# A change to a kernel

A Trainium2 kernel in raw Bass. Each change is traced through the code before it is run; then its result is given, and at the end why.

## The inputs

From the reference program:

~~~python
kernel_name = 'mk_adj_resnorm_d1_adj_r2_3b1262'
_drawn_inputs = setup_inputs
def setup_inputs(seed: int=0):
    np.random.seed(seed)
    _w = jnp.asarray
    def _rec_inputs():
        import jax
        import jax.numpy as jnp
        _gk = jax.random.key(seed)
        x = -0.0002928 + 1 * jax.random.normal(jax.random.fold_in(_gk, 1), (16, 512, 256), jnp.float32)
        _w = (1.0 + jnp.arange(512, dtype=jnp.float32)) ** (-0.5)
        _w = _w / _w.mean()
        _pij = jnp.clip(0.015625 * _w[:, None] * _w[None, :], 0.0, 1.0)
        _a = jax.random.uniform(jax.random.fold_in(_gk, 2), (16, 512, 512)) < _pij
        _a = jnp.logical_or(_a, jnp.swapaxes(_a, -1, -2))
        _a = jnp.logical_or(_a, jnp.eye(512, dtype=bool))
        _af = _a.astype(jnp.float32)
        _af = _af * jax.random.uniform(jax.random.fold_in(_gk, 3), (16, 512, 512), jnp.float32, 0.05, 1)
        adj = _af
        return (x, adj)
    x, adj = _rec_inputs()
    def _L0_gnn_setup():
        import jax, jax.numpy as jnp
        import numpy as np
        B, N, DIN, DOUT, K = (4, 1024, 256, 256, 3)
        key = jax.random.key(seed)
        ks = jax.random.split(key, 8)
        X = jax.random.normal(ks[0], (B, N, DIN), dtype=jnp.float32)
        A = jax.random.uniform(ks[1], (B, N, N), dtype=jnp.float32)
        Wv = jax.random.normal(ks[2], (DIN, DOUT), dtype=jnp.float32) * 0.02
        bv = jax.random.normal(ks[3], (DOUT,), dtype=jnp.float32) * 0.02
        aw = jax.random.normal(ks[4], (2 * DOUT, 1), dtype=jnp.float32) * 0.05
        ab = jax.random.normal(ks[5], (1,), dtype=jnp.float32) * 0.05
        Wk = jax.random.normal(ks[6], (K, DIN, DOUT), dtype=jnp.float32) * 0.02
        bk = jax.random.normal(ks[7], (K, DOUT), dtype=jnp.float32) * 0.02
        return {'X': X, 'A': A, 'Wv': Wv, 'bv': bv, 'aw': aw, 'ab': ab, 'Wk': Wk, 'bk': bk}
    _L0_gnn_all = _L0_gnn_setup()
    _L0_gnn_in = {k: v for k, v in _L0_gnn_all.items() if k in ('Wv', 'bv', 'aw', 'ab', 'Wk', 'bk')}
    del _L0_gnn_all
    return {'x': x, 'adj': adj, 'L0_gnn_Wv': _L0_gnn_in['Wv'], 'L0_gnn_bv': _L0_gnn_in['bv'], 'L0_gnn_aw': _L0_gnn_in['aw'], 'L0_gnn_ab': _L0_gnn_in['ab'], 'L0_gnn_Wk': _L0_gnn_in['Wk'], 'L0_gnn_bk': _L0_gnn_in['bk']}
def setup_inputs(seed=0):
    import zlib
    import numpy as np
    out = dict(_drawn_inputs(seed))
    spreads = {}
    factors = {'L0_gnn_Wv': 4.355, 'L0_gnn_bv': 23.591, 'L0_gnn_aw': 4.428}
    for name, (base, spread) in spreads.items():
        noise = np.random.default_rng([zlib.crc32(name.encode()), seed]).standard_normal(out[name].shape)
        drawn = base * np.exp(spread * noise) if base else spread * noise
        out[name] = jnp.asarray(drawn.astype(out[name].dtype))
    for name, factor in factors.items():
        out[name] = (out[name] * factor).astype(out[name].dtype)
    return out
~~~

## The kernel

This version passes the check below. Parts that the changes do not touch are left out, as marked.

~~~python
from contextlib import ExitStack
import concourse.bass as bass
from concourse import mybir
ALU = mybir.AluOpType
ACT = mybir.ActivationFunctionType
F32 = mybir.dt.float32
F32R = mybir.dt.float32r
P = 128
ROWSUM_EPS = 1e-12
LN_EPS = 1e-5
PAR = 2
WARM_UP = 4, 5
def build(nc, xT, adjT, x, WvT, a_bv, ab, Wk, bk, out):
    G, N, D = x.shape
    NB = N // P
    KB = D // P
    STEPS = Wk.shape[0]
    assert NB == 4 and KB == 2 and STEPS == 3 and G % 2 == 0
    WA = 2 * D
    WB = D + 2
    SJ, SI = D, D + 1
    U1 = D + 2
    PAIR = NB // 2
    HALF = N // 2
# ... lines 25 to 28 left out
    def done(g4, n):
        return g4 + n
    with ExitStack() as ctx:
        def sb(name, shape, dt=F32):
            return ctx.enter_context(nc.sbuf_tensor(name, shape, dt))
        def ps(name, shape):
            return ctx.enter_context(nc.psum_tensor(name, shape, F32))
        def sem(name):
            return ctx.enter_context(nc.semaphore(name))
# ... lines 38 to 40 left out
        wvT = sb("wvT", [P, KB, D])
        a_bv_sb = sb("a_bv_sb", [P, KB, 3])
        bk_ab = sb("bk_ab", [STEPS, D + 2])
        ones = sb("ones", [P, P])
        bias_row = sb("bias_row", [P, WB])
        ident = sb("ident", [P, P])
        xT_in = [sb(f"xT_in{u}", [P, KB, N]) for u in range(PAR)]
        adj_in = [sb(f"adj_in{u}", [P, NB, N]) for u in range(PAR)]
        x_in = [sb(f"x_in{u}", [P, NB, D]) for u in range(PAR)]
        xT_hi = [sb(f"xT_hi{u}", [P, KB, N], F32R) for u in range(PAR)]
        xT_lo = [sb(f"xT_lo{u}", [P, KB, N], F32R) for u in range(PAR)]
        g0s = [sb(f"g0s{u}", [P, NB, WB]) for u in range(PAR)]
        g1 = [sb(f"g1_{u}", [P, NB, D]) for u in range(PAR)]
        factors = [sb(f"factors{u}", [P, NB, 2]) for u in range(PAR)]
        g2_hi = [sb(f"g2_hi{u}", [P, NB, U1], F32R) for u in range(PAR)]
        g2_lo = [sb(f"g2_lo{u}", [P, NB, D], F32R) for u in range(PAR)]
        alpha = sb("alpha", [P, NB, N])
        al_hi = [sb(f"al_hi{u}", [P, NB, N], F32R) for u in range(PAR)]
        al_lo = [sb(f"al_lo{u}", [P, NB, N], F32R) for u in range(PAR)]
        denom = sb("denom", [P, NB])
        rcp = [sb(f"rcp{u}", [P, NB]) for u in range(PAR)]
# ... lines 62 to 70 left out
        var_eps = sb("var_eps", [P, NB])
        minus_mean = sb("minus_mean", [P, NB])
        rstd = sb("rstd", [P, NB])
        shift = sb("shift", [P, NB])
        res = [sb(f"res{u}", [P, NB, D]) for u in range(PAR)]
        ps_a = ps("ps_a", [P, 2, WA])
        ps_b = ps("ps_b", [P, 512])
        ps_z = ps("ps_z", [P, N])
        ps_u = ps("ps_u", [P, NB, 512])
        w_loaded = sem("w_loaded")
        w12_loaded = sem("w12_loaded")
        v_loaded = sem("v_loaded")
        x0_loaded = sem("x0_loaded")
        rows_loaded = sem("rows_loaded")
# ... lines 85 to 92 left out
        setup = sem("setup")
# ... lines 94 to 96 left out
        x_split = sem("x_split")
        wa_done = sem("wa_done")
        wb_done = sem("wb_done")
        g1_ready = sem("g1_ready")
        g2_ready = sem("g2_ready")
        g0s_ready = sem("g0s_ready")
        z_done = sem("z_done")
        factors_done = sem("factors_done")
        ones_ready = sem("ones_ready")
        exp_done = sem("exp_done")
        alpha_done = sem("alpha_done")
        alh_ready = sem("alh_ready")
        al_ready = sem("al_ready")
        t1_done = sem("t1_done")
# ... lines 111 to 122 left out
        norm_ready = sem("norm_ready")
# ... lines 124 to 127 left out
        LOOPED = 4 * (G - 2)
        @block.sync
        def _(sp):
            def load_xT(q, u, first=False):
                if not first:
                    sp.wait_ge(x_split, done(8 * q + 4 * u, -4))
                sp.dma_start(xT_in[u][:, :, :], xT_of[q, u]).then_inc(xT_loaded[u], 16)
            def load_adj(q, u, first=False):
                if not first:
                    sp.wait_ge(alpha_done, done(8 * q + 4 * u, -4))
                sp.dma_start(adj_in[u][:, :, :], adjT_of[q, u]).then_inc(adj_loaded[u], 16)
            def load_x(q, u, first=False):
                if not first:
                    sp.wait_ge(y_done, done(8 * q + 4 * u, -4))
                sp.dma_start(x_in[u][:, :, :].rearrange("p b d -> p (b d)"), x_of[q, u]).then_inc(x_loaded[u], 16)
            sp.dma_start(wvT[:, :, :], WvT).then_inc(v_loaded, 16)
            sp.dma_start(w_raw[:, :, WA:WA + D], Wk[0].rearrange("(k p) n -> p k n", p=P)).then_inc(w_loaded, 16)
            sp.dma_start(bk_ab[:, 0:D], bk).then_inc(rows_loaded, 16)
# ... lines 146 to 176 left out
        def _(pool):
            nc.gpsimd.memset(bk_ab[:, D:D + 2], 0.0).then_inc(zeroed, 1)
            nc.gpsimd.memset(ident[:, :], 0.0).then_inc(zeroed, 1)
            nc.gpsimd.memset(ones[:, :], 1.0)
            pool.wait_ge(zeroed, 2)
            nc.gpsimd.affine_select(out=ident[:, :], in_=ident[:, :], compare_op=ALU.not_equal, fill=1.0, base=0,
                                    pattern=[[-1, P]], channel_multiplier=1).then_inc(ident_ready, 1)
            nc.gpsimd.memset(minus_half[:, :], -0.5).then_inc(zeroed, 1)
            for u in range(PAR):
                nc.gpsimd.memset(g2_hi[u][:, :, D:U1].bitcast(F32), 1.0).then_inc(ones_ready, 1)
            pool.wait_ge(zeroed, 3)
            for g4, u in ((4, 1), (8, 0)):
                pool.wait_ge(xh_ready, done(g4, 4))
                pool.wait_ge(x_split, g4)
                if g4 >= 8:
                    pool.wait_ge(wa_done, done(g4, -4))
                nc.gpsimd.tensor_tensor(xT_lo[u][:, :, :], xT_in[u][:, :, :], xT_hi[u][:, :, :].bitcast(F32),
                                        ALU.subtract).then_inc(x_split, 4)
            def mean(g4, half):
                rows = slice(2 * half, 2 * half + 2)
                pool.wait_ge(y_done, done(g4, 2 * half + 2))
                if half == 0 and (not isinstance(g4, int) or g4 > 0):
                    pool.wait_ge(norm_ready, g4)
                nc.gpsimd.tensor_scalar(minus_mean[:, rows], y_sum[:, rows], -1.0 / D, None, ALU.mult)\
                    .then_inc(mean_done, 2)
            def norm(g4, half):
                rows = slice(2 * half, 2 * half + 2)
                n = done(g4, 2 * half + 2)
                pool.wait_ge(dev_done, n)
                nc.gpsimd.tensor_scalar(var_eps[:, rows], dev_sum[:, rows], 1.0 / D, LN_EPS, ALU.mult, ALU.add)\
                    .then_inc(eps_done, 2)
                if half == 0 and (not isinstance(g4, int) or g4 > 0):
                    pool.wait_ge(res_ready, g4)
                pool.wait_ge(eps_done, n)
                nc.gpsimd.tensor_tensor(rstd[:, rows], var_eps[:, rows], minus_half[:, :], ALU.pow)\
                    .then_inc(rstd_done, 2)
                pool.wait_ge(mean_done, n)
                pool.wait_ge(rstd_done, n)
                nc.gpsimd.tensor_tensor(shift[:, rows], minus_mean[:, rows], rstd[:, rows], ALU.mult)\
                    .then_inc(norm_ready, 2)
            def both(g4):
                mean(g4, 0)
                mean(g4, 1)
                norm(g4, 0)
                norm(g4, 1)
            both(0)
            with pool.Fori(4, 4 * G - 4, 4) as g4:
                both(g4)
            norm(4 * G - 4, 0)
            norm(4 * G - 4, 1)
        @block.tensor
        def _(pe):
            def products_a(g4, u, blocks):
                for b in blocks:
                    if b >= 2 or not isinstance(g4, int) or g4 >= 4:
                        pe.wait_ge(g2_ready, done(g4, b - 1))
                    rows = slice(b * P, (b + 1) * P)
                    for k in range(KB):
                        bank = ps_a[:, b % 2, :]
                        nc.tensor.matmul(bank, xT_hi[u][:, k, rows], w_hi[:, k, 0:WA], start=k == 0, stop=False)
                        nc.tensor.matmul(bank, xT_hi[u][:, k, rows], w_lo[:, k, 0:WA], start=False, stop=False)
                        end = nc.tensor.matmul(bank, xT_lo[u][:, k, rows], w_hi[:, k, 0:WA], start=False,
                                               stop=k == KB - 1)
                    end.then_inc(wa_done, 1)
            def products_b(g4, u, b, start=False):
                if isinstance(g4, int) and g4 == 0 and b % 2 == 0:
                    pe.wait_ge(x_split, done(g4, b + 2))
                elif b == 0:
                    pe.wait_ge(x_split, done(g4, 4))
                if not start:
                    pe.wait_ge(g0s_ready, done(g4, b))
                elif g4 > 0:
                    pe.wait_ge(g0s_ready, done(g4, b - 3))
                rows = slice(b * P, (b + 1) * P)
                bank = ps_u[:, b, 0:WB] if start else ps_b[:, 0:WB]
                for k in range(KB):
                    cols = slice(WA, WA + WB)
                    nc.tensor.matmul(bank, xT_hi[u][:, k, rows], w_hi[:, k, cols], start=k == 0, stop=False)
                    nc.tensor.matmul(bank, xT_hi[u][:, k, rows], w_lo[:, k, cols], start=False, stop=False)
                    end = nc.tensor.matmul(bank, xT_lo[u][:, k, rows], w_hi[:, k, cols], start=False,
                                           stop=k == KB - 1)
                end.then_inc(wb_done, 1)
            def spread_si(g4, u):
                pe.wait_ge(g0s_ready, done(g4, 4))
                if not isinstance(g4, int) or g4 > 0:
                    pe.wait_ge(exp_done, g4)
                for b in range(NB):
                    end = nc.tensor.transpose(ps_z[:, b * P:(b + 1) * P],
                                              g0s[u][:, b, SI:SI + 1].to_broadcast([P, P]), ident[:, :])
                end.then_inc(z_done, 4)
            def apply_1(g4, u, b, after_first=False, sources=range(NB)):
                if sources[0] == 0:
                    if after_first:
                        pe.wait_ge(v_done, done(g4, b - 3))
                    elif not isinstance(g4, int) or g4 > 0:
                        pe.wait_ge(h_done, done(g4, b - 3))
                    else:
                        pe.wait_ge(g0s_ready, done(4, b + 1))
                cols = slice(b * P, (b + 1) * P)
                for j in sources:
                    if b == 0 and j % 2 == 0:
                        pe.wait_ge(al_ready, done(g4, j + 2))
                        pe.wait_ge(g2_ready, done(g4, j + 2))
                    nc.tensor.matmul(ps_u[:, b, 0:U1], al_hi[u][:, j, cols], g2_hi[u][:, j, :], start=j == 0,
                                     stop=False)
                    nc.tensor.matmul(ps_u[:, b, 0:D], al_hi[u][:, j, cols], g2_lo[u][:, j, :], start=False,
                                     stop=False)
                    end = nc.tensor.matmul(ps_u[:, b, 0:U1], al_lo[u][:, j, cols], g2_hi[u][:, j, :], start=False,
                                           stop=j == NB - 1)
                if NB - 1 in sources:
                    end.then_inc(t1_done, 1)
            def apply_2(g4, u, b, sources=range(NB), bank=None):
                pe.wait_ge(v_ready, done(g4, max(sources) + 1))
                bank = ps_u[:, b, 0:D] if bank is None else bank
                cols = slice(b * P, (b + 1) * P)
                for j in sources:
                    nc.tensor.matmul(bank, al_hi[u][:, j, cols], v_hi[u][:, j, :], start=j == 0, stop=False)
                    nc.tensor.matmul(bank, al_hi[u][:, j, cols], v_lo[u][:, j, :], start=False, stop=False)
                    end = nc.tensor.matmul(bank, al_lo[u][:, j, cols], v_hi[u][:, j, :], start=False,
                                           stop=j == NB - 1)
                if NB - 1 in sources:
                    end.then_inc(t2_done, 1)
            ALL = range(NB)
            def warm_up(products):
                for _ in range(products):
                    nc.tensor.matmul(ps_a[:, 0, 0:P], ident[:, :], ident[:, :], start=True, stop=True)
            pe.wait_ge(ident_ready, 1)
            warm_up(WARM_UP[0])
            pe.wait_ge(v_loaded, 32)
            for k in range(KB):
                for e in range(KB):
                    end = nc.tensor.matmul(ps_z[:, 2 * k:2 * k + 2], wvT[:, e, k * P:(k + 1) * P], a_bv_sb[:, e, 0:2],
                                           start=e == 0, stop=e == KB - 1)
            end.then_inc(score_done, 1)
            warm_up(WARM_UP[1])
            pe.wait_ge(w_ready, 1)
            products_b(0, 0, 0, start=True)
            products_b(0, 0, 1, start=True)
            pe.wait_ge(rows_loaded, 32)
            nc.tensor.matmul(ps_b[:, 0:D + 2], ones[0:STEPS, :], bk_ab[:, :], start=True, stop=False)
            for e in range(KB):
                end = nc.tensor.matmul(ps_b[:, D:D + 2], a_bv_sb[:, e, 2:3].to_broadcast([P, P]), a_bv_sb[:, e, 0:2],
                                       start=False, stop=e == KB - 1)
            end.then_inc(bias_done, 1)
            products_b(0, 0, 2, start=True)
            products_b(0, 0, 3, start=True)
            pe.wait_ge(w_ready, 2)
            products_a(0, 0, [0])
            spread_si(0, 0)
            products_a(0, 0, ALL[1:3])
            products_b(4, 1, 0, start=True)
            products_b(4, 1, 1, start=True)
            products_a(0, 0, ALL[3:])
            products_b(4, 1, 2, start=True)
            products_b(4, 1, 3, start=True)
            pe.wait_ge(ones_ready, 2)
            for b in ALL:
                apply_1(0, 0, b, sources=ALL[:2])
            spread_si(4, 1)
            products_a(4, 1, [0])
            for b in ALL:
                apply_1(0, 0, b, sources=ALL[2:])
            with pe.Fori(0, LOOPED, 8) as pair4:
                for u in range(PAR):
                    g4 = pair4 + 4 * u
                    products_a(g4 + 4, 1 - u, ALL[1:3])
                    products_b(g4 + 8, u, 0)
                    products_a(g4 + 4, 1 - u, ALL[3:])
                    apply_2(g4, u, 0)
                    apply_2(g4, u, 1)
                    apply_2(g4, u, 2)
                    products_b(g4 + 8, u, 1)
                    apply_2(g4, u, 3)
                    products_b(g4 + 8, u, 2)
                    apply_1(g4 + 4, 1 - u, 0)
                    products_b(g4 + 8, u, 3)
                    apply_1(g4 + 4, 1 - u, 1)
                    spread_si(g4 + 8, u)
                    apply_1(g4 + 4, 1 - u, 2)
                    products_a(g4 + 8, u, [0])
                    apply_1(g4 + 4, 1 - u, 3)
            products_a(LOOPED + 4, 1, ALL[1:])
            for b in ALL[:3]:
                apply_2(LOOPED, 0, b)
            for b in ALL:
                apply_1(LOOPED + 4, 1, b, after_first=b == 3)
            pe.wait_ge(g0s_ready, 4 * G)
            apply_2(LOOPED, 0, 3, bank=ps_b[:, 0:D])
            for sources in (ALL[:2], ALL[2:]):
                for b in ALL:
                    if sources[0] == 0:
                        pe.wait_ge(v_done, done(LOOPED + 4, b + 1))
                    apply_2(LOOPED + 4, 1, b, sources)
        @block.scalar
        def _(act):
            def split_x(g4, u, loads):
                act.wait_ge(xT_loaded[u], loads)
                if not isinstance(g4, int) or g4 >= 8:
                    act.wait_ge(wa_done, done(g4, -4))
                nc.scalar.activation(xT_hi[u][:, :, :], xT_in[u][:, :, :], ACT.Copy).then_inc(xh_ready, 4)
            def leave_a(g4, u, b):
                act.wait_ge(wa_done, done(g4, b + 1))
                if b == 0 and (not isinstance(g4, int) or g4 >= 8):
                    act.wait_ge(t1_done, done(g4, -4))
                    act.wait_ge(v_done, done(g4, -4))
                nc.scalar.activation(g2_hi[u][:, b, 0:D], ps_a[:, b % 2, D:WA], ACT.Copy)
                nc.scalar.activation(g1[u][:, b, :], ps_a[:, b % 2, 0:D], ACT.Copy).then_inc(g1_ready, 1)
            def factor(g4, u):
                act.wait_ge(g0s_ready, done(g4, 4))
                if not isinstance(g4, int) or g4 >= 8:
                    act.wait_ge(denom_done, done(g4, -4))
                nc.scalar.activation(factors[u][:, :, :], g0s[u][:, :, D:WB], ACT.Exp, scale=0.2)\
                    .then_inc(factors_done, 4)
            def exponential(g4, u, b):
                if b == 0:
                    act.wait_ge(z_done, done(g4, 4))
                    if not isinstance(g4, int) or g4 > 0:
                        act.wait_ge(al_ready, g4)
                nc.scalar.activation(alpha[:, b, :], ps_z[:, :], ACT.Exp, scale=-0.8, bias=g0s[u][:, b, SJ:SJ + 1])\
                    .then_inc(exp_done, 1)
            def alpha_high(g4, u, half):
                act.wait_ge(alpha_done, done(g4, 2 * half + 2))
                if half == 0 and (not isinstance(g4, int) or g4 >= 8):
                    act.wait_ge(t2_done, done(g4, -4))
                rows = slice(2 * half, 2 * half + 2)
                nc.scalar.activation(al_hi[u][:, rows, :], alpha[:, rows, :], ACT.Copy).then_inc(alh_ready, 2)
            def v_high(g4, u, half):
                act.wait_ge(v_done, done(g4, 2 * half + 2))
                if half == 0 and (not isinstance(g4, int) or g4 >= 8):
                    act.wait_ge(t2_done, done(g4, -4))
                rows = slice(2 * half, 2 * half + 2)
                nc.scalar.activation(v_hi[u][:, rows, :], v[u][:, rows, :], ACT.Copy).then_inc(vh_ready, 2)
            def deviation(g4, u, b, stores=0):
                act.wait_ge(mean_done, done(g4, b + 1))
                if b == 0 and (not isinstance(g4, int) or g4 >= 8):
                    act.wait_ge(stored[u], stores)
                nc.scalar.activation(res[u][:, b, :], y[u][:, b, :], ACT.Square, bias=minus_mean[:, b:b + 1],
                                     accum_out=dev_sum[:, b:b + 1]).then_inc(dev_done, 1)
            def deviations(g4, u, half, stores=0):
                deviation(g4, u, 2 * half, stores)
                deviation(g4, u, 2 * half + 1)
            def normalise(g4, u, half, blocks=2):
                act.wait_ge(norm_ready, done(g4, 2 * half + 2))
                for b in range(2 * half, 2 * half + blocks):
                    nc.scalar.activation(res[u][:, b, :], y[u][:, b, :], ACT.Identity, bias=shift[:, b:b + 1],
                                         scale=rstd[:, b:b + 1]).then_inc(res_ready, 1)
            def store(q, g4, u):
                act.wait_ge(res_ready, done(g4, 4))
                act.dma_start(out_of[q, u], res[u][:, :, :].rearrange("p b d -> p (b d)")).then_inc(stored[u], 16)
            act.dma_start(a_bv_sb[:, :, :], a_bv).then_inc(v_loaded, 16)
            act.dma_start(xT_in[0][:, :, 0:HALF], xT_of[0, 0][:, :, 0:HALF]).then_inc(x0_loaded, 16)
            act.dma_start(xT_in[0][:, :, HALF:N], xT_of[0, 0][:, :, HALF:N]).then_inc(xT_loaded[0], 16)
            act.wait_ge(ident_ready, 1)
            nc.scalar.activation(warm[:, :], ident[:, 0:1], ACT.Exp)
            act.wait_ge(x0_loaded, 16)
            nc.scalar.activation(xT_hi[0][:, :, 0:HALF], xT_in[0][:, :, 0:HALF], ACT.Copy).then_inc(xh_ready, 2)
            act.wait_ge(setup, 2)
            act.wait_ge(w_loaded, 16)
            nc.scalar.activation(w_hi[:, :, WA:], w_raw[:, :, WA:], ACT.Copy).then_inc(w_hi_ready, 1)
# ... lines 436 to 455 left out
            def finish(q, g4, u):
                normalise(g4, u, 0)
                normalise(g4, u, 1)
                store(q, g4, u)
            def step(q, g4, u, first=False, prepare=True, split=True, xT_loads=0, stores=0):
                leave_a(g4 + 4, 1 - u, 0)
                v_high(g4, u, 0)
                leave_a(g4 + 4, 1 - u, 1)
                v_high(g4, u, 1)
                leave_a(g4 + 4, 1 - u, 2)
                leave_a(g4 + 4, 1 - u, 3)
                alpha_high(g4 + 4, 1 - u, 0)
                alpha_high(g4 + 4, 1 - u, 1)
                if not first:
                    deviations(g4 - 4, 1 - u, 1)
                    finish(q, g4 - 4, 1 - u)
                if prepare:
                    factor(g4 + 8, u)
                if split:
                    split_x(g4 + 12, 1 - u, xT_loads)
                if prepare:
                    for b in range(NB):
                        exponential(g4 + 8, u, b)
                deviations(g4, u, 0, stores)
            LAST = G // PAR - 1
# ... lines 481 to 508 left out
        def _(dve):
            def split_x(g4, u):
                dve.wait_ge(x_split, g4)
                dve.wait_ge(xh_ready, done(g4, 4))
                nc.vector.tensor_tensor(xT_lo[u][:, :, :], xT_in[u][:, :, :], xT_hi[u][:, :, :].bitcast(F32),
                                        ALU.subtract).then_inc(x_split, 4)
            def leave_b(g4, u, b, start=False):
                dve.wait_ge(wb_done, done(g4, b + 1))
                if not isinstance(g4, int) or g4 >= 8:
                    dve.wait_ge(h_done, done(g4, b - 7))
                bank = ps_u[:, b, 0:WB] if start else ps_b[:, 0:WB]
                nc.vector.tensor_tensor(g0s[u][:, b, :], bank, bias_row[:, :], ALU.add)\
                    .then_inc(g0s_ready, 1)
            def g2_low(g4, u, b):
                dve.wait_ge(g1_ready, done(g4, b + 1))
                nc.vector.tensor_tensor(g2_lo[u][:, b, :], ps_a[:, b % 2, D:WA], g2_hi[u][:, b, 0:D].bitcast(F32),
                                        ALU.subtract).then_inc(g2_ready, 1)
            def times_adj(g4, u, half, loads=0):
                dve.wait_ge(exp_done, done(g4, 2 * half + 2))
                if half == 0:
                    dve.wait_ge(factors_done, done(g4, 4))
                    dve.wait_ge(adj_loaded[u], loads)
                for b in (2 * half, 2 * half + 1):
                    nc.vector.scalar_tensor_tensor(alpha[:, b, :], alpha[:, b, :], factors[u][:, b, 0:1],
                                                   adj_in[u][:, b, :], ALU.max, ALU.mult).then_inc(alpha_done, 1)
            def alpha_low(g4, u, half):
                dve.wait_ge(alh_ready, done(g4, 2 * half + 2))
                rows = slice(2 * half, 2 * half + 2)
                nc.vector.tensor_tensor(al_lo[u][:, rows, :], alpha[:, rows, :], al_hi[u][:, rows, :].bitcast(F32),
                                        ALU.subtract).then_inc(al_ready, 2)
            def row_sums(g4, u, half):
                rows = slice(2 * half, 2 * half + 2)
                dve.wait_ge(t1_done, done(g4, 2 * half + 2))
                nc.vector.scalar_tensor_tensor(denom[:, rows], factors[u][:, rows, 1], ROWSUM_EPS, ps_u[:, rows, D],
                                               ALU.mult, ALU.add).then_inc(denom_done, 2)
            def invert(g4, u, half):
                rows = slice(2 * half, 2 * half + 2)
                dve.wait_ge(denom_done, done(g4, 2 * half + 2))
                nc.vector.reciprocal(rcp[u][:, rows], denom[:, rows]).then_inc(rcp_done, 2)
            def combine(g4, u, half):
                dve.wait_ge(rcp_done, done(g4, 2 * half + 2))
                for b in range(2 * half, 2 * half + 2):
                    nc.vector.scalar_tensor_tensor(v[u][:, b, :], ps_u[:, b, 0:D], rcp[u][:, b:b + 1], g1[u][:, b, :],
                                                   ALU.mult, ALU.add).then_inc(v_done, 1)
            def v_low(g4, u, half):
                dve.wait_ge(vh_ready, done(g4, 2 * half + 2))
                rows = slice(2 * half, 2 * half + 2)
                nc.vector.tensor_tensor(v_lo[u][:, rows, :], v[u][:, rows, :], v_hi[u][:, rows, :].bitcast(F32),
                                        ALU.subtract).then_inc(v_ready, 2)
            def hidden(g4, u, b, bank=None):
                dve.wait_ge(t2_done, done(g4, b + 1))
                bank = ps_u[:, b, 0:D] if bank is None else bank
                nc.vector.scalar_tensor_tensor(h[:, b, :], bank, rcp[u][:, b:b + 1], g0s[u][:, b, 0:D],
                                               ALU.mult, ALU.add).then_inc(h_done, 1)
            def residual(g4, u, b, loads):
                dve.wait_ge(h_done, done(g4, b + 1))
                if b == 0:
                    dve.wait_ge(x_loaded[u], loads)
                    if not isinstance(g4, int) or g4 > 0:
                        dve.wait_ge(mean_done, g4)
                    if not isinstance(g4, int) or g4 >= 8:
                        dve.wait_ge(res_ready, done(g4, -4))
                nc.vector.scalar_tensor_tensor(y[u][:, b, :], h[:, b, :], 0.0, x_in[u][:, b, :], ALU.max, ALU.add,
                                               accum_out=y_sum[:, b:b + 1]).then_inc(y_done, 1)
            dve.wait_ge(score_done, 1)
            for a, scale in enumerate((1.0, -1.0)):
                nc.vector.tensor_scalar(w_raw[:, :, WA + D + a],
                                        ps_z[:, 0:2 * KB].rearrange("p (k a) -> p k a", a=2)[:, :, a], scale, None,
                                        ALU.mult).then_inc(setup, 1)
            def first_split(half):
                nodes = slice(half * HALF, (half + 1) * HALF)
                dve.wait_ge(xh_ready, 2 * half + 2)
                nc.vector.tensor_tensor(xT_lo[0][:, :, nodes], xT_in[0][:, :, nodes],
                                        xT_hi[0][:, :, nodes].bitcast(F32), ALU.subtract).then_inc(x_split, 2)
            first_split(0)
            dve.wait_ge(w_hi_ready, 1)
            nc.vector.tensor_tensor(w_lo[:, :, WA:], w_raw[:, :, WA:], w_hi[:, :, WA:].bitcast(F32), ALU.subtract)\
                .then_inc(w_ready, 1)
            first_split(1)
            dve.wait_ge(w_hi_ready, 2)
            nc.vector.tensor_tensor(w_lo[:, :, 0:WA], w_raw[:, :, 0:WA], w_hi[:, :, 0:WA].bitcast(F32), ALU.subtract)\
                .then_inc(w_ready, 1)
            dve.wait_ge(bias_done, 1)
            nc.vector.tensor_copy(bias_row[:, 0:WB], ps_b[:, 0:WB]).then_inc(setup, 1)
            dve.wait_ge(setup, 3)
            nc.vector.tensor_tensor(bias_row[:, SJ:SJ + 1], bias_row[:, SJ:SJ + 1], bias_row[:, SI:SI + 1], ALU.add)\
                .then_inc(setup, 1)
            dve.wait_ge(setup, 4)
            nc.vector.memset(bias_row[:, SI:SI + 1], 0.0).then_inc(setup, 1)
            dve.wait_ge(setup, 5)
            leave_b(0, 0, 0, start=True)
            leave_b(0, 0, 1, start=True)
            leave_b(0, 0, 2, start=True)
            leave_b(0, 0, 3, start=True)
            g2_low(0, 0, 0)
            times_adj(0, 0, 0, 16)
            g2_low(0, 0, 1)
            leave_b(4, 1, 0, start=True)
            alpha_low(0, 0, 0)
            leave_b(4, 1, 1, start=True)
            times_adj(0, 0, 1)
            g2_low(0, 0, 2)
            leave_b(4, 1, 2, start=True)
            g2_low(0, 0, 3)
            leave_b(4, 1, 3, start=True)
            alpha_low(0, 0, 1)
            times_adj(4, 1, 0, 16)
            row_sums(0, 0, 0)
            invert(0, 0, 0)
            combine(0, 0, 0)
            def step(g4, u, prepare=True, split=True, x_loads=0, adj_loads=0):
                g2_low(g4 + 4, 1 - u, 0)
                row_sums(g4, u, 1)
                invert(g4, u, 1)
                combine(g4, u, 1)
                g2_low(g4 + 4, 1 - u, 1)
                v_low(g4, u, 0)
                v_low(g4, u, 1)
                g2_low(g4 + 4, 1 - u, 2)
                times_adj(g4 + 4, 1 - u, 1)
                g2_low(g4 + 4, 1 - u, 3)
                hidden(g4, u, 0)
                if prepare:
                    leave_b(g4 + 8, u, 0)
                alpha_low(g4 + 4, 1 - u, 0)
                hidden(g4, u, 1)
                if prepare:
                    leave_b(g4 + 8, u, 1)
                alpha_low(g4 + 4, 1 - u, 1)
                hidden(g4, u, 2)
                residual(g4, u, 0, x_loads)
                hidden(g4, u, 3)
                if prepare:
                    leave_b(g4 + 8, u, 2)
                residual(g4, u, 1, x_loads)
                residual(g4, u, 2, x_loads)
                if prepare:
                    leave_b(g4 + 8, u, 3)
                residual(g4, u, 3, x_loads)
                if split:
                    split_x(g4 + 12, 1 - u)
                if prepare:
                    times_adj(g4 + 8, u, 0, adj_loads)
                row_sums(g4 + 4, 1 - u, 0)
                invert(g4 + 4, 1 - u, 0)
                combine(g4 + 4, 1 - u, 0)
            step(0, 0, x_loads=16, adj_loads=32)
            step(4, 1, x_loads=16, adj_loads=32)
            with dve.Fori(8, LOOPED - 8, 8) as pair4:
                for u in range(PAR):
                    step(pair4 + 4 * u, u, x_loads=2 * pair4 + 16, adj_loads=2 * pair4 + 32)
            step(LOOPED - 8, 0, x_loads=8 * G - 16, adj_loads=8 * G)
            step(LOOPED - 4, 1, split=False, x_loads=8 * G - 16, adj_loads=8 * G)
# ... lines 662 to 680 left out
            invert(LOOPED + 4, 1, 0)
            combine(LOOPED + 4, 1, 0)
            v_low(LOOPED + 4, 1, 0)
            row_sums(LOOPED + 4, 1, 1)
            invert(LOOPED + 4, 1, 1)
            combine(LOOPED + 4, 1, 1)
            hidden(LOOPED, 0, 3, bank=ps_b[:, 0:D])
            residual(LOOPED, 0, 3, 8 * G)
            v_low(LOOPED + 4, 1, 1)
            def last_mean(b):
                dve.wait_ge(y_done, done(LOOPED + 4, b + 1))
                if b == 0:
                    dve.wait_ge(norm_ready, LOOPED + 4)
                nc.vector.tensor_scalar(minus_mean[:, b:b + 1], y_sum[:, b:b + 1], -1.0 / D, None, ALU.mult)\
                    .then_inc(mean_done, 1)
# ... lines 696 to 706 left out
            last_mean(3)
            dve.wait_ge(norm_ready, 4 * G)
            nc.vector.tensor_scalar(res[1][:, 3, :], y[1][:, 3, :], rstd[:, 3:4], shift[:, 3:4], ALU.mult, ALU.add)\
                .then_inc(last_block, 1)
def kernel(x, adj, L0_gnn_Wv, L0_gnn_bv, L0_gnn_aw, L0_gnn_ab, L0_gnn_Wk, L0_gnn_bk):
# ... lines 712 to 715 left out
    G, N, D = x.shape
    NB, KB = N // P, D // P
# ... lines 718 to 726 left out
    ins = [nc.dram_tensor(f"{k}_dram", a.shape, mybir.dt.from_np(a.dtype), kind="ExternalInput").ap()
           for k, a in arrays.items()]
    out = nc.dram_tensor("out_dram", x.shape, F32, kind="ExternalOutput").ap()
# ... lines 730 to 733 left out
~~~

## The check

Each version is built for the chip and then run in the instruction-level simulator with its race detector on. The run must end, and the outputs must be finite and agree with the reference within bounds. A version can fail by a data race, a semaphore race, a deadlock, NaN or inf, wrong values, a read of memory that it has not written, or a refusal by the build. The simulator fills memory that was never written with NaN and refuses most reads of bytes that still belong to an earlier tile.

## Change 1, to the kernel above

~~~diff
--- before.py
+++ after.py
@@ -10,6 +10,7 @@
 LN_EPS = 1e-5
 PAR = 2
 WARM_UP = 4, 5
+SQUARE = 32
 def build(nc, xT, adjT, x, WvT, a_bv, ab, Wk, bk, out):
     G, N, D = x.shape
     NB = N // P
@@ -52,6 +53,8 @@
         g0s = [sb(f"g0s{u}", [P, NB, WB]) for u in range(PAR)]
         g1 = [sb(f"g1_{u}", [P, NB, D]) for u in range(PAR)]
         factors = [sb(f"factors{u}", [P, NB, 2]) for u in range(PAR)]
+        si_turn = sb("si_turn", [P, NB, SQUARE])
+        si_wide = sb("si_wide", [P, P // SQUARE, NB, SQUARE])
         g2_hi = [sb(f"g2_hi{u}", [P, NB, U1], F32R) for u in range(PAR)]
         g2_lo = [sb(f"g2_lo{u}", [P, NB, D], F32R) for u in range(PAR)]
         alpha = sb("alpha", [P, NB, N])
@@ -74,8 +77,7 @@
         shift = sb("shift", [P, NB])
         res = [sb(f"res{u}", [P, NB, D]) for u in range(PAR)]
         ps_a = ps("ps_a", [P, 2, WA])
-        ps_b = ps("ps_b", [P, 512])
-        ps_z = ps("ps_z", [P, N])
+        ps_b = ps("ps_b", [P, 2, 512])
         ps_u = ps("ps_u", [P, NB, 512])
         w_loaded = sem("w_loaded")
         w12_loaded = sem("w12_loaded")
@@ -101,6 +103,8 @@
         g2_ready = sem("g2_ready")
         g0s_ready = sem("g0s_ready")
         z_done = sem("z_done")
+        si_turned = sem("si_turned")
+        si_copied = sem("si_copied")
         factors_done = sem("factors_done")
         ones_ready = sem("ones_ready")
         exp_done = sem("exp_done")
@@ -214,14 +218,36 @@
                 pool.wait_ge(rstd_done, n)
                 nc.gpsimd.tensor_tensor(shift[:, rows], minus_mean[:, rows], rstd[:, rows], ALU.mult)\
                     .then_inc(norm_ready, 2)
-            def both(g4):
+            def spread_si(g4):
+                if not isinstance(g4, int) or g4 > 8:
+                    pool.wait_ge(norm_ready, done(g4, -8))
+                else:
+                    pool.wait_ge(x_split, 12)
+                pool.wait_ge(si_turned, done(g4, -4))
+                for q in range(P // SQUARE):
+                    for n, to in ((2 * q, q), (2 * q + 1, q ^ 1)):
+                        if n > 0:
+                            pool.wait_ge(si_copied, 10 * g4 + 4 * n - 80)
+                        nc.gpsimd.tensor_scalar(si_wide[to * SQUARE:(to + 1) * SQUARE, q, :, :],
+                                                si_turn[q * SQUARE:(q + 1) * SQUARE, :, :], 1.0, None, ALU.mult)\
+                            .then_inc(si_copied, 4)
+                for n, here, there in ((8, 0, 2), (9, 2, 0)):
+                    pool.wait_ge(si_copied, 10 * g4 + 4 * n - 80)
+                    nc.gpsimd.tensor_scalar(si_wide[there * SQUARE:(there + 2) * SQUARE, here:here + 2, :, :],
+                                            si_wide[here * SQUARE:(here + 2) * SQUARE, here:here + 2, :, :], 1.0,
+                                            None, ALU.mult).then_inc(si_copied, 4)
+                pool.wait_ge(si_copied, 10 * g4 - 40)
+            def both(g4, prepare=True):
+                if prepare:
+                    spread_si(g4 + 8)
                 mean(g4, 0)
                 mean(g4, 1)
                 norm(g4, 0)
                 norm(g4, 1)
             both(0)
-            with pool.Fori(4, 4 * G - 4, 4) as g4:
+            with pool.Fori(4, 4 * G - 8, 4) as g4:
                 both(g4)
+            both(4 * G - 8, prepare=False)
             norm(4 * G - 4, 0)
             norm(4 * G - 4, 1)
         @block.tensor
@@ -244,11 +270,11 @@
                 elif b == 0:
                     pe.wait_ge(x_split, done(g4, 4))
                 if not start:
-                    pe.wait_ge(g0s_ready, done(g4, b))
+                    pe.wait_ge(g0s_ready, done(g4, b - 1))
                 elif g4 > 0:
                     pe.wait_ge(g0s_ready, done(g4, b - 3))
                 rows = slice(b * P, (b + 1) * P)
-                bank = ps_u[:, b, 0:WB] if start else ps_b[:, 0:WB]
+                bank = ps_u[:, b, 0:WB] if start else ps_b[:, b % 2, 0:WB]
                 for k in range(KB):
                     cols = slice(WA, WA + WB)
                     nc.tensor.matmul(bank, xT_hi[u][:, k, rows], w_hi[:, k, cols], start=k == 0, stop=False)
@@ -256,12 +282,12 @@
                     end = nc.tensor.matmul(bank, xT_lo[u][:, k, rows], w_hi[:, k, cols], start=False,
                                            stop=k == KB - 1)
                 end.then_inc(wb_done, 1)
-            def spread_si(g4, u):
+            def spread_early_si(g4, u):
                 pe.wait_ge(g0s_ready, done(g4, 4))
-                if not isinstance(g4, int) or g4 > 0:
+                if g4 > 0:
                     pe.wait_ge(exp_done, g4)
                 for b in range(NB):
-                    end = nc.tensor.transpose(ps_z[:, b * P:(b + 1) * P],
+                    end = nc.tensor.transpose(ps_b[:, 0, b * P:(b + 1) * P],
                                               g0s[u][:, b, SI:SI + 1].to_broadcast([P, P]), ident[:, :])
                 end.then_inc(z_done, 4)
             def apply_1(g4, u, b, after_first=False, sources=range(NB)):
@@ -305,7 +331,7 @@
             pe.wait_ge(v_loaded, 32)
             for k in range(KB):
                 for e in range(KB):
-                    end = nc.tensor.matmul(ps_z[:, 2 * k:2 * k + 2], wvT[:, e, k * P:(k + 1) * P], a_bv_sb[:, e, 0:2],
+                    end = nc.tensor.matmul(ps_b[:, 1, 2 * k:2 * k + 2], wvT[:, e, k * P:(k + 1) * P], a_bv_sb[:, e, 0:2],
                                            start=e == 0, stop=e == KB - 1)
             end.then_inc(score_done, 1)
             warm_up(WARM_UP[1])
@@ -313,16 +339,16 @@
             products_b(0, 0, 0, start=True)
             products_b(0, 0, 1, start=True)
             pe.wait_ge(rows_loaded, 32)
-            nc.tensor.matmul(ps_b[:, 0:D + 2], ones[0:STEPS, :], bk_ab[:, :], start=True, stop=False)
+            nc.tensor.matmul(ps_b[:, 0, 0:D + 2], ones[0:STEPS, :], bk_ab[:, :], start=True, stop=False)
             for e in range(KB):
-                end = nc.tensor.matmul(ps_b[:, D:D + 2], a_bv_sb[:, e, 2:3].to_broadcast([P, P]), a_bv_sb[:, e, 0:2],
+                end = nc.tensor.matmul(ps_b[:, 0, D:D + 2], a_bv_sb[:, e, 2:3].to_broadcast([P, P]), a_bv_sb[:, e, 0:2],
                                        start=False, stop=e == KB - 1)
             end.then_inc(bias_done, 1)
             products_b(0, 0, 2, start=True)
             products_b(0, 0, 3, start=True)
             pe.wait_ge(w_ready, 2)
             products_a(0, 0, [0])
-            spread_si(0, 0)
+            spread_early_si(0, 0)
             products_a(0, 0, ALL[1:3])
             products_b(4, 1, 0, start=True)
             products_b(4, 1, 1, start=True)
@@ -332,10 +358,11 @@
             pe.wait_ge(ones_ready, 2)
             for b in ALL:
                 apply_1(0, 0, b, sources=ALL[:2])
-            spread_si(4, 1)
+            spread_early_si(4, 1)
             products_a(4, 1, [0])
             for b in ALL:
                 apply_1(0, 0, b, sources=ALL[2:])
+            pe.wait_ge(exp_done, 8)
             with pe.Fori(0, LOOPED, 8) as pair4:
                 for u in range(PAR):
                     g4 = pair4 + 4 * u
@@ -343,15 +370,14 @@
                     products_b(g4 + 8, u, 0)
                     products_a(g4 + 4, 1 - u, ALL[3:])
                     apply_2(g4, u, 0)
+                    products_b(g4 + 8, u, 1)
                     apply_2(g4, u, 1)
                     apply_2(g4, u, 2)
-                    products_b(g4 + 8, u, 1)
+                    products_b(g4 + 8, u, 2)
                     apply_2(g4, u, 3)
-                    products_b(g4 + 8, u, 2)
+                    products_b(g4 + 8, u, 3)
                     apply_1(g4 + 4, 1 - u, 0)
-                    products_b(g4 + 8, u, 3)
                     apply_1(g4 + 4, 1 - u, 1)
-                    spread_si(g4 + 8, u)
                     apply_1(g4 + 4, 1 - u, 2)
                     products_a(g4 + 8, u, [0])
                     apply_1(g4 + 4, 1 - u, 3)
@@ -361,7 +387,7 @@
             for b in ALL:
                 apply_1(LOOPED + 4, 1, b, after_first=b == 3)
             pe.wait_ge(g0s_ready, 4 * G)
-            apply_2(LOOPED, 0, 3, bank=ps_b[:, 0:D])
+            apply_2(LOOPED, 0, 3, bank=ps_b[:, 0, 0:D])
             for sources in (ALL[:2], ALL[2:]):
                 for b in ALL:
                     if sources[0] == 0:
@@ -388,11 +414,16 @@
                 nc.scalar.activation(factors[u][:, :, :], g0s[u][:, :, D:WB], ACT.Exp, scale=0.2)\
                     .then_inc(factors_done, 4)
             def exponential(g4, u, b):
-                if b == 0:
+                early = isinstance(g4, int) and g4 < 8
+                if b == 0 and early:
                     act.wait_ge(z_done, done(g4, 4))
-                    if not isinstance(g4, int) or g4 > 0:
+                    if g4 > 0:
                         act.wait_ge(al_ready, g4)
-                nc.scalar.activation(alpha[:, b, :], ps_z[:, :], ACT.Exp, scale=-0.8, bias=g0s[u][:, b, SJ:SJ + 1])\
+                elif b == 0:
+                    act.wait_ge(si_copied, 10 * g4 - 40)
+                    act.wait_ge(al_ready, g4)
+                nc.scalar.activation(alpha[:, b, :].rearrange("p (b q f) -> p b q f", b=NB, f=SQUARE), ps_b[:, 0, :].rearrange("p (b q f) -> p b q f", b=NB, f=SQUARE) if early else (
+                                     si_wide[:, :, :, :].rearrange('p q b f -> p b q f')), ACT.Exp, scale=-0.8, bias=g0s[u][:, b, SJ:SJ + 1])\
                     .then_inc(exp_done, 1)
             def alpha_high(g4, u, half):
                 act.wait_ge(alpha_done, done(g4, 2 * half + 2))
@@ -516,9 +547,14 @@
                 dve.wait_ge(wb_done, done(g4, b + 1))
                 if not isinstance(g4, int) or g4 >= 8:
                     dve.wait_ge(h_done, done(g4, b - 7))
-                bank = ps_u[:, b, 0:WB] if start else ps_b[:, 0:WB]
+                bank = ps_u[:, b, 0:WB] if start else ps_b[:, b % 2, 0:WB]
                 nc.vector.tensor_tensor(g0s[u][:, b, :], bank, bias_row[:, :], ALU.add)\
                     .then_inc(g0s_ready, 1)
+            def turn_si(g4, u):
+                dve.wait_ge(g0s_ready, done(g4, 4))
+                dve.wait_ge(exp_done, g4)
+                nc.vector.transpose(si_turn[:, :, :], g0s[u][:, :, SI:SI + 1].to_broadcast([P, NB, SQUARE]))\
+                    .then_inc(si_turned, 4)
             def g2_low(g4, u, b):
                 dve.wait_ge(g1_ready, done(g4, b + 1))
                 nc.vector.tensor_tensor(g2_lo[u][:, b, :], ps_a[:, b % 2, D:WA], g2_hi[u][:, b, 0:D].bitcast(F32),
@@ -573,7 +609,7 @@
             dve.wait_ge(score_done, 1)
             for a, scale in enumerate((1.0, -1.0)):
                 nc.vector.tensor_scalar(w_raw[:, :, WA + D + a],
-                                        ps_z[:, 0:2 * KB].rearrange("p (k a) -> p k a", a=2)[:, :, a], scale, None,
+                                        ps_b[:, 1, 0:2 * KB].rearrange("p (k a) -> p k a", a=2)[:, :, a], scale, None,
                                         ALU.mult).then_inc(setup, 1)
             def first_split(half):
                 nodes = slice(half * HALF, (half + 1) * HALF)
@@ -589,7 +625,7 @@
             nc.vector.tensor_tensor(w_lo[:, :, 0:WA], w_raw[:, :, 0:WA], w_hi[:, :, 0:WA].bitcast(F32), ALU.subtract)\
                 .then_inc(w_ready, 1)
             dve.wait_ge(bias_done, 1)
-            nc.vector.tensor_copy(bias_row[:, 0:WB], ps_b[:, 0:WB]).then_inc(setup, 1)
+            nc.vector.tensor_copy(bias_row[:, 0:WB], ps_b[:, 0, 0:WB]).then_inc(setup, 1)
             dve.wait_ge(setup, 3)
             nc.vector.tensor_tensor(bias_row[:, SJ:SJ + 1], bias_row[:, SJ:SJ + 1], bias_row[:, SI:SI + 1], ALU.add)\
                 .then_inc(setup, 1)
@@ -636,22 +672,23 @@
                     leave_b(g4 + 8, u, 1)
                 alpha_low(g4 + 4, 1 - u, 1)
                 hidden(g4, u, 2)
+                if prepare:
+                    leave_b(g4 + 8, u, 2)
                 residual(g4, u, 0, x_loads)
                 hidden(g4, u, 3)
                 if prepare:
-                    leave_b(g4 + 8, u, 2)
+                    leave_b(g4 + 8, u, 3)
+                    turn_si(g4 + 8, u)
                 residual(g4, u, 1, x_loads)
                 residual(g4, u, 2, x_loads)
-                if prepare:
-                    leave_b(g4 + 8, u, 3)
                 residual(g4, u, 3, x_loads)
                 if split:
                     split_x(g4 + 12, 1 - u)
-                if prepare:
-                    times_adj(g4 + 8, u, 0, adj_loads)
                 row_sums(g4 + 4, 1 - u, 0)
                 invert(g4 + 4, 1 - u, 0)
                 combine(g4 + 4, 1 - u, 0)
+                if prepare:
+                    times_adj(g4 + 8, u, 0, adj_loads)
             step(0, 0, x_loads=16, adj_loads=32)
             step(4, 1, x_loads=16, adj_loads=32)
             with dve.Fori(8, LOOPED - 8, 8) as pair4:
@@ -684,7 +721,7 @@
             row_sums(LOOPED + 4, 1, 1)
             invert(LOOPED + 4, 1, 1)
             combine(LOOPED + 4, 1, 1)
-            hidden(LOOPED, 0, 3, bank=ps_b[:, 0:D])
+            hidden(LOOPED, 0, 3, bank=ps_b[:, 0, 0:D])
             residual(LOOPED, 0, 3, 8 * G)
             v_low(LOOPED + 4, 1, 1)
             def last_mean(b):
~~~

### Trace

1. The diff in order.
   - New constant `SQUARE = 32`, tiles `si_turn` [128,4,32] and `si_wide` [128,4,4,32].
   - PSUM: `ps_b` grows to two banks and `ps_z` goes.
   - Semaphores `si_turned` and `si_copied` are added.
   - Pool: `spread_si(g4)` makes ten copies per graph, called from `both`; the loop bound becomes `4 * G - 8`, with a last `both(..., prepare=False)`.
   - PE: `products_b` alternates banks and waits `b - 1`; `spread_early_si` writes `ps_b[:, 0]`; the score goes to `ps_b[:, 1]`; a wait on `exp_done` 8 precedes the loop; products are reordered.
   - ACT: `exponential` reads `si_wide` through 4-D views.
   - DVE: `turn_si` is new, `leave_b` is moved earlier, `times_adj` is moved after `combine`.

2. PSUM space. `ps_a` has 2 banks, `ps_b` 2, `ps_u` 4: eight, as before (2+1+1+4). SBUF growth is 512 + 2048 bytes per partition; the total cannot be formed because tiles are left out.

3. Does the transpose give the right layout? `turn_si` reads g0s SI broadcast to [P,4,32], and 32x32 blocks are transposed: si_turn[32q+i, b, f] = s[32q+f, b], independent of i. So each quadrant q holds, in all 32 rows, s of nodes b*128+32q+f. `si_wide[p, q, b, f]` should be that for every p. The exponential reads 'p q b f -> p b q f' and node b*128+q*32+f matches the alpha view "(b q f)". The layout is right if every partition is filled.

4. Coverage. For q=0: to=0 and 1. q=1: to 1 and 0. q=2: to 2 and 3. q=3: to 3 and 2. So partitions 0-63 hold q 0,1 and 64-127 hold q 2,3. n=8: here=0, there=2: source partitions 0-63, q 0:2, destination partitions 64-127. n=9: source 64-127, q 2:4, destination 0-63. Full coverage. Shapes agree: [32,4,32] and [64,2,4,32].

5. Are cross-partition Pool copies legal? The input starts at one quadrant and the output at another, starts 0/32/64/96 with 32 rows or 0/64 with 64. The Trainium skill gives core k its own 16 partitions for ordinary compute, but states no refusal for an offset between input and output starts. A Pool instruction reading what another core wrote needs a semaphore; every copy waits on `si_copied` for the preceding one. `tensor_scalar` with 1.0 in fp32 is exact. Data stays in SBUF.

6. Copy counts. Each copy increments 4, ten copies give 40 per graph. First graph g4=8: before n, wait 10*8+4n-80 = 4n, which equals n copies. At n=0 the wait is skipped; the last wait is 80-40=40. g4=12: base 120-80=40, right. Exponential at g4=8 waits 10*8-40=40; g4=12 waits 80. Right. One engine makes all increments, each chained, so values are unambiguous.

7. `si_turned` adds 4 per graph; the first is g4=8, wait 8-4=4; g4=12, 8. Right.

8. WAR on `si_turn`: graph 12's transpose overwrites what Pool read for graph 8. `turn_si(12)` waits `exp_done` 12. Exponentials of graph 8 (counts 9 to 12) follow ACT's wait on `si_copied` 40, so all copies are complete. For g4=8, `exp_done` 8 is early. Closed.

9. WAR on `si_wide`: Pool's spread for 12 overwrites what exponentials of 8 read. Pool waits `si_turned` 8, which follows `turn_si(12)`, which waited `exp_done` 12: all four exponentials of 8 done. Closed transitively.

10. What is `norm_ready` for in `spread_si`? For g4=12 it waits 4, Pool's own norm of graph 0; for 8 it waits `x_split` 12. Pool itself did 4 and 8 at x_split: `for g4, u in ((4, 1), (8, 0))` takes it to 12. Satisfied by Pool's own earlier work. These make Pool's own order explicit. No hang.

11. Deadlock: Pool order is spread(8), mean(0), norm(0), spread(12), mean(4)... DVE step(0): leave_b(8,0..3), turn_si(8), after residual(0,0). turn_si needs g0s_ready 12 and `exp_done` 8. exp(4) comes from ACT's preamble, left out, as before. residual(0,0) has no mean wait (g4=0). step(4): residual(4,b=0) waits `mean_done` 4, given by Pool mean(0), which follows spread(8), which needs only turn_si(8) in step(0). Then step(4) turn_si(12) comes after residual(4,0) and needs `exp_done` 12: ACT step(0) exponential(8) waits `si_copied` 40 and `al_ready` 8. al_ready 8 is alpha_low(4) in DVE step(0). ACT step(0) before exponential: first, so no deviations; factor(8) g0s_ready 12; split_x(12), waits wa_done 8, PE's. Fine. ACT then deviations(0,0) waits mean_done 2 after spread(8). Fine.

12. Steady state g: ACT step(4) waits deviations(0, half 1), finish(0) needs norm(0): Pool norm(0) follows dev_done 4. deviation 2,3 of graph 0 are in ACT step(4) after alpha_high(8). alpha_high(8) needs alpha_done(8), both halves: times_adj(8,0) at end of DVE step(0) and times_adj(8,1) in step(4) after combine(4,1), before turn_si(12). Pool is in norm(0) then; DVE step(4) residual(4,0) needs mean_done 4 (given). residual waits res_ready only for g4>=8: done(8,-4)=4, finish(0), ACT step(4). Fine. Pool spread(12) after norm(0): turn_si(12) in DVE step(4) requires exp_done 12, earlier. ACT step(4) exponential(12) follows finish(0), norm(0) finished by Pool before spread(12): no cycle. DVE step(4)'s turn_si does not wait ACT finish. residual(4,1..3) follow it. Good.

13. DVE tail: times_adj(8,0) now after combine(4,0); combine needs t1_done of 4, from apply_1(4) in PE, which needs al_ready 8 (alpha_low earlier in the step) and g2_ready 8 (earlier), h_done. At first trip apply_1(4,b) waits h_done(4,b-3)=b+1, in the step. PE products_a(8,0,[0]) sits before apply_1(4,3), with b=0 waiting g2_ready(8-1)=7: g2_low(4,2), fine. Row_sums(4,0) needs t1_done 6: apply_1(4,0..1), fine.

14. PE order: products_b(8,1) waits g0s_ready 8+0=8; b=2 waits 9, leave_b(8,0), freed bank 0; b=3 waits 10. b=0 waits 7; from graph 12 on (count 11) bank 0 was last used by b=2 of the preceding graph: right; b=1 then waits 12 for b=3. DVE leave_b(8,2) comes before hidden(0,3); PE emits products_b 2 before apply_2 3. leave_b(8,1) after alpha_low(4,0), needs al_high. leave_b(8,3) after hidden(0,3), products_b 3 after apply_2 3. No cycle. For PSUM bank 0 at first loop trip: early transposes read by exponentials of 4; `pe.wait_ge(exp_done, 8)` closes it. exp(4) needs al_ready 4 and z_done only, before the loop.

15. Early bank 0: bias group in ps_b[:,0], read by tensor_copy before leave_b; spread_early_si(0) waits g0s_ready 4, after. Score in bank 1, read by DVE before `setup`; ACT waits setup 2, w_hi then w_ready then products_b. Bank 1 is next written at loop products_b(8,1), long after. Bias group in bank 0 differs from score's bank. The end: `apply_2(LOOPED,0,3, bank=ps_b[:,0])` waits g0s_ready 4G. Closed.

16. Does the wait removal of PE z_done leave exponential unsafe? `alpha` WAR is `al_ready` g4; bias g0s SJ: si_copied follows turn_si's g0s_ready wait. g0s(8) rewriting is guarded by h_done in leave_b, but also by readers of SI/SJ of two graphs before: leave_b(16,u=0) vs exponential(8) and turn_si(8): h_done(8) follows alpha of 8. Closed. At DVE, `factors`/`times_adj` first half waits exp_done g4+2, factors_done, unchanged. denom_done(g4,-4) unchanged.

17. Race detail: times_adj after combine: `row_sums(4)` and denom chain on `denom` rows: order unchanged. times_adj(8) writes alpha, al_low(4) earlier and exp waits al_ready. Fine.

18. Last trips: DVE prepare in all steps up to g4=LOOPED-4 gives turn_si up to LOOPED+4=4G-4. Pool loop runs g4=4..4G-12, spreads 12..4G-4; both(4G-8, False). Matches. Means up to 4G-8, norm 4G-4 by Pool, as before.

19. ACT operand legality: alpha view [128,4,4,32] mergeable; si_wide input is partition plus three dims, strides 32,128,1. Output dims alpha 128,32,1. Four dims fit the ISA's 4-D layout. PSUM early view likewise. DVE transpose: source step 0 in the last dim, [P,4,32] to [P,4,32], one input; 32x32 blocks over the flattened free size 128. Whether the builder accepts a broadcast 3-D transpose is not stated by the Trainium skill; sizes are multiples of 32, and the block reading is natural. fp32 transposition moves bits.

20. Weighing: the ten-copy chain, si_wide reuse and the bank sharing all close, the riskiest access being the Pool overwrite of `si_wide`, closed by `dve.wait_ge(exp_done, g4)` via `si_turned`. Residual risk is the broadcast transpose. Forecast: it passes.

Verdict before the run: it passes the check (chance of passing: 77 in 100).

### Result

The version passed the check.

## Why change 1 passed

A near version failed with a data race:

~~~text
RaceCondition: Serialization hazard (Pool instruction with Q7 core 2 writing SBUF partitions 32-47 then Pool instruction with Q7 core 0 writing SBUF partitions 32-47): the earlier instruction is Pool instruction #13 and engine Pool is only synchronized with Pool instructions through #10 when the current instruction issues; two Q7 cores both reading, or both writing, the same 16 SBUF partitions at the same time can corrupt data and hang the Pool engine (seen on trn2 hardware). Make the Pool engine wait for the earlier instruction's completion before it issues the current one.
Earlier instruction:
[cut]
~~~

From that version to this one (the hunks that bear on the fault; 11 others are left out):

~~~diff
--- before.py
+++ after.py
@@ -103,7 +103,7 @@
         g2_ready = sem("g2_ready")
         g0s_ready = sem("g0s_ready")
+        z_done = sem("z_done")
         si_turned = sem("si_turned")
-        si_pairs = sem("si_pairs")
-        si_spread = sem("si_spread")
+        si_copied = sem("si_copied")
         factors_done = sem("factors_done")
         ones_ready = sem("ones_ready")
@@ -190,16 +190,4 @@
                 nc.gpsimd.memset(g2_hi[u][:, :, D:U1].bitcast(F32), 1.0).then_inc(ones_ready, 1)
             pool.wait_ge(zeroed, 3)
-            def spread_si(g4):
-                pool.wait_ge(si_turned, done(g4, 4))
-                for q in range(P // QUARTER):
-                    for to in (q, q ^ 1):
-                        nc.gpsimd.tensor_scalar(si_wide[to * QUARTER:(to + 1) * QUARTER, q, :, :],
-                                                si_quarter[q * QUARTER:(q + 1) * QUARTER, :, :], -0.8, None,
-                                                ALU.mult).then_inc(si_pairs, 1)
-                pool.wait_ge(si_pairs, 2 * g4 + 8)
-                for here, there in ((0, 2), (2, 0)):
-                    nc.gpsimd.tensor_scalar(si_wide[there * QUARTER:(there + 2) * QUARTER, here:here + 2, :, :],
-                                            si_wide[here * QUARTER:(here + 2) * QUARTER, here:here + 2, :, :], 1.0,
-                                            None, ALU.mult).then_inc(si_spread, 2)
             for g4, u in ((4, 1), (8, 0)):
                 pool.wait_ge(xh_ready, done(g4, 4))
@@ -209,5 +197,4 @@
                 nc.gpsimd.tensor_tensor(xT_lo[u][:, :, :], xT_in[u][:, :, :], xT_hi[u][:, :, :].bitcast(F32),
                                         ALU.subtract).then_inc(x_split, 4)
-                spread_si(g4 - 4)
             def mean(g4, half):
                 rows = slice(2 * half, 2 * half + 2)
@@ -232,8 +219,27 @@
                 nc.gpsimd.tensor_tensor(shift[:, rows], minus_mean[:, rows], rstd[:, rows], ALU.mult)\
                     .then_inc(norm_ready, 2)
+            def spread_si(g4):
+                if not isinstance(g4, int) or g4 > 8:
+                    pool.wait_ge(norm_ready, done(g4, -8))
+                else:
+                    pool.wait_ge(x_split, 12)
+                pool.wait_ge(si_turned, done(g4, -4))
+                for q in range(P // SQUARE):
+                    for n, to in ((2 * q, q), (2 * q + 1, q ^ 1)):
+                        if n > 0:
+                            pool.wait_ge(si_copied, 10 * g4 + 4 * n - 80)
+                        nc.gpsimd.tensor_scalar(si_wide[to * SQUARE:(to + 1) * SQUARE, q, :, :],
+                                                si_turn[q * SQUARE:(q + 1) * SQUARE, :, :], 1.0, None, ALU.mult)\
+                            .then_inc(si_copied, 4)
+                for n, here, there in ((8, 0, 2), (9, 2, 0)):
+                    pool.wait_ge(si_copied, 10 * g4 + 4 * n - 80)
+                    nc.gpsimd.tensor_scalar(si_wide[there * SQUARE:(there + 2) * SQUARE, here:here + 2, :, :],
+                                            si_wide[here * SQUARE:(here + 2) * SQUARE, here:here + 2, :, :], 1.0,
+                                            None, ALU.mult).then_inc(si_copied, 4)
+                pool.wait_ge(si_copied, 10 * g4 - 40)
             def both(g4, prepare=True):
-                mean(g4, 0)
                 if prepare:
                     spread_si(g4 + 8)
+                mean(g4, 0)
                 mean(g4, 1)
                 norm(g4, 0)
~~~

The copies are where it could most easily break. In a Pool compute instruction the Q7 cores are counted from the operand's start partition (settled fact). A copy to `si_wide[32:64]` therefore puts core 0 on partitions 32-47, where a 128-row operand from partition 0 has core 2. The message gives the rule: two cores both reading, or both writing, the same 16 partitions need the earlier instruction's completion first; it speaks of partitions, not of bytes.

The near version's `spread_si` waits only on `si_turned` and, once, on `si_pairs`. Its eight first copies follow each other and the `xT_lo` subtract without a completion wait. The message, as far as it is printed, does not give the code lines of the pair. Core 0 on partitions 32-47 fits a copy with `to` = 1 as the later instruction; #13 is likely that 128-row subtract.

In this version the first spread has `pool.wait_ge(x_split, 12)`, which is Pool's own second subtract. Later spreads wait for `norm_ready` at `done(g4, -8)`, Pool's latest `shift` write. Copies 1 to 9 each wait for their predecessor through `10 * g4 + 4 * n - 80`, and `pool.wait_ge(si_copied, 10 * g4 - 40)` drains the tenth before `mean`. Moving `spread_si` ahead of `mean(g4, 0)` makes `norm_ready` cover everything earlier. The data side also holds: `exp_done` guards reuse of `si_turn` and, through `si_turned`, of `si_wide`.

On a chip. No chip run of this version is shown, and a pass in the simulator leaves that open.

The trace in hindsight. Steps 6 and 10 decided it, though only partly: step 10 saw that the waits "make Pool's own order explicit" but never named the hazard of two cores on one 16-partition group, and step 20 ranked the `si_wide` overwrite as the riskiest access instead.

Step 5 is false in "every copy waits on `si_copied` for the preceding one": nine of ten do. The first skips that wait and relies on `x_split` 12 or `norm_ready`, as steps 6 and 10 show.

Steps 11 and 14 rest on left-out ACT preamble lines for the exponentials of the second graph. Step 19 guessed that the build takes the broadcast transpose and that it works in 32x32 blocks; the pass settles both for the build and the simulator.

To carry over. When Pool compute instructions with different start partitions follow each other, map each operand's cores from its start and check for a completion wait wherever two cores read, or write, the same 16 partitions. Include the Pool instructions just before and after the new block.
